# A change to a kernel

A Trainium2 kernel in raw Bass. Each change is traced through the code before it is run; then its result is given, and at the end why.

## The kernel

This version passes the check below. Parts that the changes do not touch are left out, as marked.

~~~python
from contextlib import ExitStack
import numpy as np
import concourse.bass as bass
from concourse import mybir
F32 = mybir.dt.float32
BF16 = mybir.dt.bfloat16
ALU = mybir.AluOpType
ACT = mybir.ActivationFunctionType
AX_X = mybir.AxisListType.X
P = 128
Q_PARTS = (0, 0, 1, 0, 2, 1)
K_PARTS = (0, 1, 0, 2, 0, 1)
# ... lines 13 to 18 left out
B_COLS = 640 + 8 * 128
# ... lines 20 to 36 left out
        for part in range(3):
# ... lines 38 to 42 left out
    def wait_ge(self, sem, value):
        name = sem.name
        if value > self.passed.get(name, 0):
            self.e.wait_ge(sem, value)
            self.passed[name] = value
def semaphores(nc, ctx, stage, names):
    return {n: ctx.enter_context(nc.semaphore(f"{stage}_{n}")) for n in names.split()}
class Net:
    def __init__(self, nc, ctx, B, L, D):
        self.nc, self.B, self.L, self.D = nc, B, L, D
        self.T = L // P
        sb = lambda n, s, d=F32: ctx.enter_context(nc.sbuf_tensor(n, s, d))
# ... lines 55 to 61 left out
        self.mean_var = sb("mean_var", [P, B * self.T, 2])
        self.rstd = sb("rstd", [P, B * self.T])
        self.banks = [ctx.enter_context(nc.psum_tensor(f"bank{i}", [P, 512], F32)) for i in range(8)]
        self.ident = self.cf[:, F_IDENT:F_IDENT + P]
        self.ones = self.cf[:, F_ONES:F_ONES + P]
# ... lines 67 to 81 left out
    for tt in range(2):
# ... lines 83 to 89 left out
STACK = 6 * HD
# ... lines 91 to 94 left out
    for pair in range(2):
# ... lines 96 to 101 left out
UNITS = units_of_group()
N_UNITS = len(UNITS)
# ... lines 104 to 106 left out
ATTEND = ((3,), (2,), (1, 0))
BACK_LAG = 10
TURN_SLOT = 3
S_BUFS, INV_BUFS, PROB_BUFS = 11, 3, 13
# ... lines 111 to 117 left out
def attended_by(n):
    g, u = divmod(n, N_UNITS)
    part = max(k for k, blocks in enumerate(ATTEND) for _, ib, _ in UNITS[u] if ib in blocks)
    return 3 * g + part + 1
def product(e, net, n, bank, qs, ks, rows, mask, stacks=2):
# ... lines 123 to 132 left out
def attend(e, g, part, o_bank, values_ones, prob, bufs=PROB_BUFS, stacks=2):
# ... lines 134 to 146 left out
        half, at = divmod(n, HALF_UNITS)
# ... lines 148 to 155 left out
class AttentionWeights:
    def __init__(self, net, ctx, kind, args):
        self.net, self.kind, self.args = net, kind, args
        sb = lambda n, s: ctx.enter_context(net.nc.sbuf_tensor(f"{kind}_{n}", s, F32))
        D = net.D
# ... lines 161 to 171 left out
    def load(self, q):
        a, D = self.args, self.net.D
# ... lines 174 to 190 left out
def load_start(net, ctx, x_dram, cf_dram, cb_dram, weights):
    nc = net.nc
    net.x_loaded = [ctx.enter_context(nc.semaphore(f"x{b}_loaded")) for b in range(net.B)]
    s = semaphores(nc, ctx, "start", "const_b const_f")
    with nc.sbuf_tensor("stage_b", [P, B_COLS], F32) as stage, nc.Block() as block:
# ... lines 196 to 223 left out
    g, at = divmod(n - RATIO_GROUP, N_UNITS)
    return g if at == 0 and 0 <= g < groups else None
def ratio_row_at(n, rows):
    for step, at in enumerate(RATIO_ROW):
# ... lines 228 to 243 left out
def ratio_attention(net, w):
    nc, B, L, D, T = net.nc, net.B, net.L, net.D, net.T
    halves, total = 2 * B, 2 * B * HALF_UNITS
    post = ratio_post_uses(total)
    with ExitStack() as ctx:
        s = semaphores(nc, ctx, "ratio", RATIO_SEMS)
        sb = lambda n, sh, d=F32: ctx.enter_context(nc.sbuf_tensor(f"ratio_{n}", sh, d))
        qs = sb("q_stack", [P, 2, HALF, L], BF16)
        ks = sb("k_stack", [P, 2, HALF, L], BF16)
        xnT = sb("xn_T", [P, 2, L])
        xn = sb("xn", [P, 2, D])
# ... lines 255 to 268 left out
        sq = sb("squares", [P, 2, L])
# ... lines 270 to 275 left out
        bk = net.banks
        den_bank, dot_banks, exp_banks, o_bank, prep_bank, post_bank = bk[0], bk[1:3], bk[3:5], bk[5], bk[6], bk[7]
        sides = "qk"
        gathered = lambda half: (s[f"gathered{half % 2}"], 16 * 14 * (half // 2 + 1))
        def pe(q):
            e = q.e
            def turn_x(b, pair):
                use = ratio_prep(b, f"x{pair}")
                q.wait_ge(s["xn"], 2 * b + pair + 1)
                q.wait_ge(s["prep_read"], use - 1)
                turn_blocks(e, prep_bank, lambda t: xn[:, t % 2, :], pair, net.ident).then_inc(s["prep_filled"])
# ... lines 287 to 372 left out
            for n in range(total + 2 * HALF_UNITS):
# ... lines 374 to 390 left out
                g, part = divmod(n - BACK_LAG - N_UNITS, N_UNITS)
# ... lines 392 to 396 left out
        def act(q):
            e = q.e
            def inverse_root(n):
                wd = width(UNITS[n % N_UNITS])
                to = inv[:, n % INV_BUFS, 0:wd]
# ... lines 402 to 418 left out
            def keep_x(b, pair):
                q.wait_ge(s["prep_filled"], ratio_prep(b, f"x{pair}"))
                e.activation(xnT[:, :, pair * 256:(pair + 1) * 256],
                             prep_bank[:, :].rearrange("p (c t) -> p c t", c=2), ACT.Copy).then_inc(s["prep_read"])
# ... lines 423 to 465 left out
        def dve(q):
            e = q.e
            def normal(b, pair):
                q.wait_ge(net.x_loaded[b], 16)
                q.wait_ge(s["rstd"], b + 1)
                q.wait_ge(s["bn_aggr"], b + 1)
                q.wait_ge(s["prep_filled"], ratio_prep(b, "x0") if pair else ratio_prep(b - 1, "x1") if b else 0)
                for tt in range(2):
                    t = b * T + 2 * pair + tt
                    i = e.tensor_scalar(xn[:, tt, :], net.x[:, t, :], net.mean_var[:, t, 0:1],
                                        net.rstd[:, t:t + 1], ALU.subtract, ALU.mult)
                i.then_inc(s["xn"])
# ... lines 478 to 542 left out
            def add_row(b, pair):
                xs = net.x[:, b * T + 2 * pair:b * T + 2 * pair + 2, :]
# ... lines 545 to 560 left out
            ones = lambda stack: stack[STACK:P, :, :, :].rearrange("p s h t -> p (s h t)").bitcast(F32)
# ... lines 562 to 565 left out
            for n in range(total + 2 * HALF_UNITS):
# ... lines 567 to 584 left out
                g, part = divmod(n - BACK_LAG - N_UNITS, N_UNITS)
                if 0 <= g < total // N_UNITS and part == len(ATTEND) - 1:
                    keep_group(g)
        def pool(q):
# ... lines 589 to 595 left out
            def split_maxima(pair):
                ms = pair % M_BUFS
                part = lambda k: m_parts[:, ms, 8 * k:8 * k + 8]
# ... lines 599 to 617 left out
            ones = lambda stack: stack[STACK:P, :, :, :].rearrange("p s h t -> p (s h t)").bitcast(F32)
# ... lines 619 to 704 left out
ZEROED_LAG = 18
FOLD_PROBS = 11
STACKS, FOLDS, TURNED = 3, 8, 3
# ... lines 708 to 711 left out
    g, at = divmod(n - GROUPS_FROM, N_UNITS)
    return g if at == 0 and 0 <= g < groups else None
def row_at(n, rows):
    for step, at in enumerate(ROW_STEPS):
# ... lines 716 to 726 left out
        b, at = row_at(n, total // HALF_UNITS // 2)
# ... lines 728 to 737 left out
        half, at = divmod(n, HALF_UNITS)
# ... lines 739 to 747 left out
def zeroed_attention(net, w):
    nc, B, L, D, T = net.nc, net.B, net.L, net.D, net.T
    halves, total = 2 * B, 2 * B * HALF_UNITS
    post = fold_uses(total)
    prep = zeroed_prep_uses(B)
    with ExitStack() as ctx:
        s = semaphores(nc, ctx, "zeroed", ZEROED_SEMS)
        sb = lambda n, sh, d=F32: ctx.enter_context(nc.sbuf_tensor(f"zeroed_{n}", sh, d))
        qs = sb("q_stack", [P, STACKS, HALF, L], BF16)
        ks = sb("k_stack", [P, STACKS, HALF, L], BF16)
        xnT = sb("xn_T", [P, 2, L])
        xn = sb("xn", [P, 2, D])
# ... lines 760 to 778 left out
        bk = net.banks
        dot_banks, exp_banks, o_bank, prep_bank, post_bank = bk[0:3], bk[3:5], bk[5], bk[6], bk[7]
# ... lines 781 to 784 left out
        def pe(q):
            e = q.e
            def turn_x(b, pair):
                q.wait_ge(s["xn"], 2 * b + pair + 1)
                q.wait_ge(s["prep_read"], prep["x", b, pair] - 1)
                turn_blocks(e, prep_bank, lambda t: xn[:, t % 2, :], pair, net.ident).then_inc(s["prep_filled"])
# ... lines 791 to 839 left out
            def turn_row(b, pair):
                q.wait_ge(s["o_tok"], 4 * b + 4)
                q.wait_ge(s["post_read"], post["turned", b, pair] - 1)
                turn_blocks(e, post_bank, lambda t: o_tok[:, t, :], pair, net.ident).then_inc(s["post_filled"])
# ... lines 844 to 867 left out
            for n in range(total + 4 * HALF_UNITS):
# ... lines 869 to 883 left out
                g, part = divmod(n - ZEROED_LAG - N_UNITS, N_UNITS)
                if 0 <= g < total // N_UNITS and part < len(ATTEND):
# ... lines 886 to 888 left out
                    attend(e, g, part, o_bank, values_ones, prob, FOLD_PROBS, STACKS).then_inc(s["attended"])
        def act(q):
            e = q.e
            def root(b):
                cols = slice(b * T, (b + 1) * T)
                q.wait_ge(s["bn_aggr"], b + 1)
                e.activation(net.rstd[:, cols], net.mean_var[:, cols, 1], ACT.Ln, bias=net.eps_ln[:, :]).then_inc(s["log_var"])
                q.wait_ge(s["log_var"], b + 1)
                e.activation(net.rstd[:, cols], net.rstd[:, cols], ACT.Exp, scale=-0.5).then_inc(s["rstd"])
            def keep_x(b, pair):
                q.wait_ge(s["prep_filled"], prep["x", b, pair])
                e.activation(xnT[:, :, pair * 256:(pair + 1) * 256],
                             prep_bank[:, :].rearrange("p (c t) -> p c t", c=2), ACT.Copy).then_inc(s["prep_read"])
            def split(half, side):
# ... lines 903 to 905 left out
                e.activation(parts[:, side, 0, :], prep_bank[:, :], ACT.Identity, bias=w.bias_qk[:, side:side + 1]).then_inc(s["hi"])
            def keep_suffix(half):
                q.wait_ge(s["prep_filled"], prep["s", half])
                q.wait_ge(s["masked_part"], 2 * (half - STACKS) + 2)
                e.activation(suffix[:, half % STACKS, :, :], prep_bank[:, :].rearrange("p (t d) -> p t d", t=T),
                             ACT.Copy).then_inc(s["prep_read"])
            def masked_weight(pair):
# ... lines 913 to 915 left out
                e.activation(c_masked[:, ms, :], neg[:, ms, :], ACT.Exp, scale=0.25).then_inc(s["c_masked"])
            def exponential(n):
# ... lines 918 to 921 left out
                e.activation(prob[:, n % FOLD_PROBS, 0:wd], exp_banks[n % 2][:, 0:wd], ACT.Exp, scale=0.25).then_inc(s["prob"])
# ... lines 923 to 932 left out
            def keep_group(g):
# ... lines 934 to 936 left out
                e.activation(o_group[:, :], o_bank[:, :], ACT.Copy).then_inc(s["o_group"])
            def keep_row(b, pair):
                q.wait_ge(s["post_filled"], post["turned", b, pair])
                e.activation(oT[:, :, :], post_bank[:, :].rearrange("p (c t) -> p c t", c=2), ACT.Copy).then_inc(s["post_read"])
# ... lines 941 to 958 left out
            for n in range(total + 4 * HALF_UNITS):
# ... lines 960 to 971 left out
                g, part = divmod(n - ZEROED_LAG - N_UNITS, N_UNITS)
                if 0 <= g < total // N_UNITS and part == len(ATTEND) - 1:
                    keep_group(g)
        def dve(q):
            e = q.e
            def normal(b, pair):
                q.wait_ge(s["rstd"], b + 1)
                q.wait_ge(s["bn_aggr"], b + 1)
                q.wait_ge(s["prep_filled"], prep["x", b, 0] if pair else prep["x", b - 1, 1] if b else 0)
                for tt in range(2):
                    t = b * T + 2 * pair + tt
                    i = e.tensor_scalar(xn[:, tt, :], net.x[:, t, :], net.mean_var[:, t, 0:1],
                                        net.rstd[:, t:t + 1], ALU.subtract, ALU.mult)
                i.then_inc(s["xn"])
            def split(half, side):
# ... lines 987 to 989 left out
                e.scalar_tensor_tensor(out=rest[:, :], in0=prep_bank[:, :], scalar=w.bias_qk[:, side:side + 1],
                                       in1=parts[:, side, 0, :], op0=ALU.add, op1=ALU.subtract).then_inc(s["prep_read"])
# ... lines 992 to 1012 left out
            def keep_maxima(pair):
                q.wait_ge(s["post_filled"], post["maxima", pair])
                q.wait_ge(*folded(pair - TURNED))
                e.tensor_copy(mT[:, pair % TURNED, :], post_bank[0:8 * FOLD_ROWS, 0:P // 2].bitcast(BF16)).then_inc(s["post_read"])
            def finish_group(g):
# ... lines 1018 to 1024 left out
                e.tensor_tensor(rec[:, :, :], view[:, :, :, HD], cnt, ALU.add).then_inc(s["den_sum"])
                e.tensor_tensor(sums, view[:, :, :, 0:HD], sums, ALU.add).then_inc(s["post_read"])
# ... lines 1027 to 1030 left out
                if b:
                    q.wait_ge(s["post_filled"], post["turned", b - 1, 1])
                e.tensor_tensor(out, sums, rec[:, :, :].unsqueeze(3).to_broadcast([P, T, GROUP, HD]), ALU.mult).then_inc(s["o_tok"])
            def add_row(b, pair):
                xs = net.x[:, b * T + 2 * pair:b * T + 2 * pair + 2, :]
                q.wait_ge(s["post_filled"], post["projected", b, pair])
                q.wait_ge(s["x_bias"], b + 1)
                e.tensor_tensor(xs, post_bank[:, :].rearrange("p (t d) -> p t d", t=2), xs, ALU.add).then_inc(s["post_read"])
# ... lines 1039 to 1075 left out
        def pool(q):
            e = q.e
            def split(half, side):
                q.wait_ge(s["mid"], 2 * half + side + 1)
                e.tensor_tensor(parts[:, side, 2, :], rest[:, :], parts[:, side, 1, :], ALU.subtract).then_inc(s["lo"])
            def masked_part(g):
# ... lines 1082 to 1084 left out
                for k in range(2):
# ... lines 1086 to 1089 left out
                    i = e.tensor_tensor(c_cnt[:, g % 2, :, 2 * k:2 * k + 2], c,
                                        net.cf[:, F_COUNT:F_COUNT + T].unsqueeze(2).to_broadcast([P, T, 2]), ALU.mult)
                i.then_inc(s["masked_part"])
            def split_maxima(pair):
                ms = pair % FOLDS
                part = lambda k: m_parts[:, pair % TURNED, 8 * k:8 * k + 8]
                q.wait_ge(s["maxima"], (pair + 1) * PAIR_UNITS)
                q.wait_ge(s["c_masked"], pair - FOLDS + 1)
                e.tensor_scalar(neg[:, ms, :], mx[:, ms, :], 0.0, -1.0, ALU.max, ALU.mult).then_inc(s["m_neg"])
# ... lines 1099 to 1103 left out
                e.tensor_copy(part(0), neg[:, ms, :]).then_inc(s["m_hi"])
                q.wait_ge(s["m_hi"], pair + 1)
                e.tensor_tensor(m_rest[:, :], neg[:, ms, :], part(0), ALU.subtract).then_inc(s["m_rest"])
                q.wait_ge(s["m_rest"], pair + 1)
                e.tensor_copy(part(1), m_rest[:, :]).then_inc(s["m_mid"])
                q.wait_ge(s["m_mid"], pair + 1)
                e.tensor_tensor(part(2), m_rest[:, :], part(1), ALU.subtract).then_inc(s["m_lo"])
            def prepare(half, at):
                if half + 2 < halves and at in Z_SPLIT_AT:
                    split(half + 2, Z_SPLIT_AT.index(at))
# ... lines 1114 to 1119 left out
            for n in range(total + 4 * HALF_UNITS):
# ... lines 1121 to 1127 left out
                if step == 0:
                    q.wait_ge(w.sem, w.loaded)
                    q.wait_ge(s["xn"], 2 * b + 2)
                    e.tensor_tensor(net.xb(b), net.xb(b), w.bias_o[:, :].unsqueeze(1).to_broadcast([P, T, D]),
                                    ALU.add).then_inc(s["x_bias"])
                g, part = divmod(n - ZEROED_LAG - N_UNITS, N_UNITS)
                if 0 <= g < total // N_UNITS and part == len(ATTEND) - 1:
                    masked_part(g)
        def sp(q):
            e = q.e
            def send_parts(half, side):
# ... lines 1139 to 1142 left out
                for part in range(3):
                    e.dma_start(part_dram[side][half % 2][part].rearrange("d h t -> h d t"),
                                parts[:, side, part, :]).then_inc(s[f"parts_{sides[side]}"], 16)
            def gather(half):
# ... lines 1147 to 1151 left out
                for stack, side, order in ((qs, 0, Q_PARTS), (ks, 1, K_PARTS)):
                    for strip, part in enumerate(order):
                        e.dma_start(stack[strip * HD:(strip + 1) * HD, dst, :, :],
                                    part_dram[side][st][part]).then_inc(sem, 16)
# ... lines 1156 to 1159 left out
            for n in range(total):
                half, at = divmod(n, HALF_UNITS)
                if half + 2 < halves:
                    if at in Z_SPLIT_AT:
                        send_parts(half + 2, Z_SPLIT_AT.index(at))
# ... lines 1165 to 1173 left out
            @block.vector
            def _(e):
                dve(Seq(e))
            @block.gpsimd
            def _(e):
                pool(Seq(e))
            @block.tensor
            def _(e):
                pe(Seq(e))
F = 1024
FC = F // P
# ... lines 1185 to 1196 stand in the diff
    nc, B, L, D, T = net.nc, net.B, net.L, net.D, net.T
    n_slots = B * FC
    PREP_AT = {"xa": 1, "xb": 2, "rank": 3}
    W_FIRST, TURNS = 17, 16
    def weight_step(n):
        b, f = divmod(n, FC)
        if b < B - 1:
            return 4 * b + f - 4 if f >= 4 else -1
        return 4 * (B - 1) + f if f < FC else -1
    order = [(0, "xa"), (0, "xb"), (0, "rank")]
    for n in range(n_slots):
        b, f = divmod(n, FC)
        for what, at in PREP_AT.items():
# ... lines 1210 to 1218 left out
    with ExitStack() as ctx:
        sb = lambda n, s, d=F32: ctx.enter_context(nc.sbuf_tensor(n, s, d))
        sems = semaphores(nc, ctx, "lowrank", """std scale xn prep_filled prep_read weights x_bias up gelu down
            rank_out post_filled post_read """ + TERNARY_SEMS)
        s = sems
        scale = sb("lowrank_x_scale", [P, B * T])
        xn = sb("lowrank_xn", [P, 2, D])
        xnT = sb("lowrank_xn_T", [P, 2, 2, L])
        hidden = sb("lowrank_hidden", [P, H_BUFS, L])
        u1 = sb("lowrank_u1", [P, 2, RANK])
        v1 = sb("lowrank_v1", [RANK, F])
        u2 = sb("lowrank_u2", [P, FC, RANK])
        v2 = sb("lowrank_v2_twice", [P, D])
        b1 = sb("lowrank_b1", [P, FC])
        b2 = sb("lowrank_b2", [P, D])
        rank_in = sb("lowrank_rank_in", [RANK, 2, L])
        rank_sums = sb("lowrank_rank_out", [P, 2, L])
        n_w = F * D // P
# ... lines 1237 to 1240 left out
        bk = net.banks
        h_banks, prep_bank, post_bank, down_banks = bk[0:2], bk[2], bk[3], bk[4:8]
        loaded = 16 * 7
        turns = [(0, row, col) for col in range(2) for row in range(0, 8, 2)] + [(1, 0, col) for col in range(8)]
        def pe(q):
            e = q.e
            def turn_x(b, pair):
                q.wait_ge(s["xn"], 2 * b + pair + 1)
                q.wait_ge(s["prep_read"], prep[b, ("xa", "xb")[pair]] - 1)
                turn_blocks(e, prep_bank, lambda t: xn[:, t % 2, :], pair, net.ident).then_inc(s["prep_filled"])
            def rank(b):
                q.wait_ge(s["weights"], loaded)
                q.wait_ge(s["prep_read"], prep[b, "rank"] - 1)
                for c in range(2):
                    i = e.matmul(prep_bank[0:RANK, :], u1[:, c, :], xnT[:, b % 2, c, :], start=(c == 0), stop=(c == 1))
                i.then_inc(s["prep_filled"])
            def prepare(b, f):
                if f in (1, 2):
                    turn_x(b, f - 1)
                if f == 3:
                    rank(b)
            def quantise(step):
                if step in (5, 10):
                    k = step // 10
                    q.wait_ge(s["w_abs_row"], k + 1)
                    q.wait_ge(s["prep_read"], prep["sum", k] - 1)
# ... lines 1267 to 1273 stand in the diff
                        i = e.transpose(prep_bank[:, j * P:(j + 1) * P],
                                        w_pos[:, k, (row + j) * cols + col * P:(row + j) * cols + (col + 1) * P], net.ident)
                    i.then_inc(s["prep_filled"])
            def up(n):
                b, f = divmod(n, FC)
                q.wait_ge(s["prep_read"], prep[b, "rank"])
                q.wait_ge(s["gelu"], n - 1)
                e.matmul(h_banks[n % 2][:, :], v1[:, f * P:(f + 1) * P], rank_in[:, b % 2, :],
                         start=True, stop=True).then_inc(s["up"])
            def down(n):
                b, f = divmod(n, FC)
                q.wait_ge(s["gelu"], n + 1)
                q.wait_ge(s["rank_out"], b - 3)
                for k in range(2):
                    i = e.matmul(down_banks[b % 4][k * RANK:(k + 1) * RANK, :], u2[:, f - 1 + k, :],
                                 hidden[:, (n - 1 + k) % H_BUFS, :], start=(f == 1), stop=(f == FC - 1), skip_group_check=True)
                i.then_inc(s["down"])
            def out(b, pair):
                q.wait_ge(s["rank_out"], b + 1)
                q.wait_ge(s["post_read"], post(b, pair) - 1)
                for tt in range(2):
                    t = 2 * pair + tt
                    i = e.matmul(post_bank[:, tt * D:(tt + 1) * D], rank_sums[:, b % 2, t * P:(t + 1) * P], v2[:, :],
# ... lines 1297 to 1300 left out
            for n in range(n_slots + FC):
                b, f = divmod(n, FC)
                if n < n_slots:
                    up(n)
                m = n - DOWN_LAG
                if 0 <= m < n_slots and m % 2:
                    down(m)
                if b + 1 < B:
                    prepare(b + 1, f)
                if n < n_slots:
# ... lines 1311 to 1313 left out
        def act(q):
            e = q.e
            e.activation(scale[:, :], net.mean_var[:, :, 1], ACT.Sqrt, bias=net.eps_ln[:, :]).then_inc(s["std"])
            for n in range(n_slots):
                b, f = divmod(n, FC)
                q.wait_ge(s["weights"], loaded)
                q.wait_ge(s["up"], n + 1)
                q.wait_ge(s["down"], (n - H_BUFS) // 2 + 1)
                e.activation(hidden[:, n % H_BUFS, :], h_banks[n % 2][:, :], ACT.Gelu_apprx_tanh,
                             bias=b1[:, f:f + 1]).then_inc(s["gelu"])
                step = weight_step(n) - W_FIRST
                if 0 <= step < TURNS:
                    k, row, col = turns[step]
                    q.wait_ge(s["prep_filled"], prep["turn", step])
                    dst = (ternary.up, ternary.down)[k]
                    e.activation(dst[:, col, row * P:(row + 2) * P], prep_bank[:, 0:2 * P], ACT.Copy).then_inc(s["prep_read"])
        def dve(q):
            e = q.e
            def normal(b, pair):
                q.wait_ge(s["scale"], 1)
                q.wait_ge(s["prep_filled"], prep[b, "xa"] if pair else prep[b - 1, "xb"] if b else 0)
                for tt in range(2):
                    t = b * T + 2 * pair + tt
                    i = e.tensor_scalar(xn[:, tt, :], net.x[:, t, :], net.mean_var[:, t, 0:1], scale[:, t:t + 1],
                                        ALU.subtract, ALU.mult)
                i.then_inc(s["xn"])
            def keep_x(b, pair):
                q.wait_ge(s["prep_filled"], prep[b, ("xa", "xb")[pair]])
                if b >= 2:
                    q.wait_ge(s["prep_read"], prep[b - 2, "rank"])
                e.tensor_copy(xnT[:, b % 2, :, pair * 256:(pair + 1) * 256],
                              prep_bank[:, :].rearrange("p (c t) -> p c t", c=2)).then_inc(s["prep_read"])
            def keep_rank(b):
                q.wait_ge(s["prep_filled"], prep[b, "rank"])
                q.wait_ge(s["up"], (b - 1) * FC)
                e.tensor_copy(rank_in[:, b % 2, :], prep_bank[0:RANK, :]).then_inc(s["prep_read"])
            def prepare(b, f):
                if f in (1, 2):
                    keep_x(b, f - 1)
                if f < 2:
                    normal(b, f)
                if f == 3:
                    keep_rank(b)
            def quantise(step):
                if step in (1, 3):
                    k = step // 2
                    q.wait_ge(s[("up_loaded", "down_loaded")[k]], 16)
                    e.scalar_tensor_tensor(out=w_pos[:, k, :], in0=w_loaded[:, k, :], scalar=-1.0, in1=w_loaded[:, k, :],
                                           op0=ALU.mult, op1=ALU.max).then_inc(s["w_abs"])
                if step in (2, 4):
                    k = step // 2 - 1
                    q.wait_ge(s["w_abs"], k + 1)
                    e.tensor_reduce(w_th[:, k, 0:1], w_pos[:, k, :], AX_X, ALU.add).then_inc(s["w_abs_row"])
                if step in (5, 10):
                    k = step // 10
                    q.wait_ge(s["prep_filled"], prep["sum", k])
                    e.tensor_scalar(w_th[:, k, 1:2], prep_bank[:, 0:1], 1.0 / (F * D), 0.5, ALU.mult, ALU.mult).then_inc(s["prep_read"])
                    q.wait_ge(s["prep_read"], prep["sum", k])
                    e.tensor_scalar(w_th[:, k, 2:3], w_th[:, k, 1:2], -1.0, None, ALU.mult).then_inc(s["neg_threshold"])
            def keep_sums(b):
                q.wait_ge(s["down"], 4 * b + 4)
                q.wait_ge(s["post_filled"], 2 * (b - 1))
                e.tensor_copy(rank_sums[:, b % 2, :], down_banks[b % 4][:, :]).then_inc(s["rank_out"])
            def add(b, pair):
                xs = net.x[:, b * T + 2 * pair:b * T + 2 * pair + 2, :]
                q.wait_ge(s["post_filled"], post(b, pair))
                q.wait_ge(s["x_bias"], b + 1)
                e.tensor_tensor(xs, post_bank[:, :].rearrange("p (t d) -> p t d", t=2), xs, ALU.add).then_inc(s["post_read"])
            zeroed.zero(q)
            q.wait_ge(s["std"], 1)
            e.reciprocal(scale[:, :], scale[:, :]).then_inc(s["scale"])
            for f in range(4):
                prepare(0, f)
            for n in range(n_slots + FC):
                b, f = divmod(n, FC)
                if b + 1 < B:
                    prepare(b + 1, f)
                if n < n_slots:
# ... lines 1392 to 1394 left out
                if b and f in (4, 5):
                    add(b - 1, f - 4)
        def pool(q):
            e = q.e
            def bias(b):
                q.wait_ge(s["weights"], loaded)
                q.wait_ge(s["xn"], 2 * b + 2)
                e.tensor_tensor(net.xb(b), net.xb(b), b2[:, :].unsqueeze(1).to_broadcast([P, T, D]), ALU.add).then_inc(s["x_bias"])
            def quantise(step):
                k, i = divmod(step - 5, 5)
                if k not in (0, 1):
                    return
                w, pos, neg = w_loaded[:, k, :], w_pos[:, k, :], w_neg[:, k, :]
                if i == 0:
                    q.wait_ge(s["prep_read"], prep["sum", k])
                    e.tensor_scalar(pos, w, w_th[:, k, 1:2], None, ALU.is_gt).then_inc(s["w_above"])
                    q.wait_ge(s["neg_threshold"], k + 1)
                    e.tensor_scalar(neg, w, w_th[:, k, 2:3], None, ALU.is_lt).then_inc(s["w_below"])
                if i == 2:
# ... lines 1414 to 1425 stand in the diff
                if b + 1 < B and f == 3:
                    bias(b + 1)
                quantise(weight_step(n))
        def sp(q):
            e = q.e
            e.dma_start(u1[:, :, :], args["U1"].rearrange("(c p) r -> p c r", p=P)).then_inc(s["weights"], 16)
            e.dma_start(v1[:, :], args["V1"]).then_inc(s["weights"], 16)
            e.dma_start(u2[:, :, :], args["U2"].rearrange("(f p) r -> p f r", p=P)).then_inc(s["weights"], 16)
            for k in range(2):
                e.dma_start(v2[k * RANK:(k + 1) * RANK, :], args["V2"]).then_inc(s["weights"], 16)
            e.dma_start(b1[:, :], args["b1"].rearrange("(f p) -> p f", p=P), allow_slow_non_contiguous=True).then_inc(s["weights"], 16)
            e.dma_start(b2[:, :], args["b2"].partition_broadcast(P)).then_inc(s["weights"], 16)
            for k, (name, rows) in enumerate((("w_up", 8), ("w_down", 2))):
                e.dma_start(w_loaded[:, k, :].rearrange("p (g n) -> p g n", g=rows),
                            ternary.args[name].rearrange("(g p) n -> p g n", p=P)).then_inc(s[("up_loaded", "down_loaded")[k]], 16)
            zeroed.load(q)
        with nc.Block() as block:
            @block.sync
            def _(e):
                sp(Seq(e))
            @block.scalar
            def _(e):
                act(Seq(e))
            @block.vector
            def _(e):
                dve(Seq(e))
            @block.gpsimd
            def _(e):
                pool(Seq(e))
# ... lines 1455 to 1506 stand in the diff
            turn_x(0, 1)
            for n in range(n_slots + FC):
# ... lines 1509 to 1575 stand in the diff
            q.wait_ge(s["scale"], 1)
            e.tensor_tensor(rms[:, :], rms[:, :], scale[:, :], ALU.mult).then_inc(s["rms"])
            q.wait_ge(s["rms"], 1)
            e.tensor_scalar(rms[:, :], rms[:, :], 1e-8, None, ALU.add).then_inc(s["rms"])
            q.wait_ge(s["rms"], 2)
# ... lines 1581 to 1605 stand in the diff
                        q.wait_ge(s["h_summed"], summed(n) - 1)
                    e.tensor_tensor(total[:, b % 2, :], total[:, b % 2, :], sq[:, n % 2, :], ALU.add).then_inc(s["h_summed"])
# ... lines 1608 to 1614 stand in the diff
        with nc.Block() as block:
            @block.sync
            def _(e):
                sp(Seq(e))
            @block.scalar
            def _(e):
                act(Seq(e))
            @block.vector
            def _(e):
                dve(Seq(e))
            @block.gpsimd
# ... lines 1626 to 1630 left out
def two_layer_kernel(nc, a, out):
    B, L, D = a["L0_attn_x"].shape
    with ExitStack() as ctx:
        net = Net(nc, ctx, B, L, D)
# ... lines 1635 to 1640 left out
        ternary = TernaryWeights(net, ctx, {k: a[f"L1_ffn_{k}"] for k in ("w_up", "w_down")})
        zeroed = AttentionWeights(net, ctx, "zeroed", {
            "w_in": a["L1_attn_Wqkv"], "b_in": a["L1_attn_bqkv"],
            "w_o": a["L1_attn_Wr"], "b_o": a["L1_attn_br"]})
        lowrank_feed_forward(net, {k: a[f"L0_ffn_{k}"] for k in ("U1", "V1", "b1", "U2", "V2", "b2")}, ternary, zeroed)
        zeroed_attention(net, zeroed)
        ternary_feed_forward(net, ternary, out)
# ... lines 1648 to 1664 left out
~~~

## The check

Each version is built for the chip and then run in the instruction-level simulator with its race detector on. The run must end, and the outputs must be finite and agree with the reference within bounds. A version can fail by a data race, a semaphore race, a deadlock, NaN or inf, wrong values, a read of memory that it has not written, or a refusal by the build. The simulator fills memory that was never written with NaN and refuses most reads of bytes that still belong to an earlier tile. The race detector takes semaphore waits and drains, with what follows from them, as order. Queue order serves between TensorE's matmuls and transposes, except in the row-tile case below; on another engine it does not order a compute instruction's write after an earlier compute instruction's read, whatever the distance. It also counts as data races, when nothing orders them, two engines on one PSUM bank and 32-partition quadrant, reads included; two matmuls from different row tiles of one tiling mode into one bank and quadrant; and two Pool instructions in which different Q7 cores both read or both write the same 16 partitions, the cores being counted from each operand's start partition. A wait on an engine's compute instruction covers its earlier compute instructions. Most reads of SBUF or PSUM bytes last written under another tensor's name are refused, padding included.

## Change 1, to the kernel above

~~~diff
--- before.py
+++ after.py
@@ -1185,12 +1185,11 @@
 RANK = 64
 DOWN_LAG = 2
 H_BUFS = 4
-TERNARY_SEMS = """up_loaded down_loaded w_abs w_abs_row w_abs_sum threshold neg_threshold w_above w_below w_t
-    w_t_less w_q"""
+TERNARY_SEMS = "up_loaded down_loaded w_abs w_abs_row neg_threshold w_above w_below w_t"
 class TernaryWeights:
     def __init__(self, net, ctx, args):
         self.net, self.args = net, args
-        sb = lambda n, s: ctx.enter_context(net.nc.sbuf_tensor(f"ternary_{n}", s, F32))
+        sb = lambda n, s: ctx.enter_context(net.nc.sbuf_tensor(f"ternary_{n}", s, BF16))
         self.up = sb("w_up_T", [P, 2, F])
         self.down = sb("w_down_T", [P, FC, net.D])
 def lowrank_feed_forward(net, args, ternary, zeroed):
@@ -1267,7 +1266,7 @@
                     e.matmul(prep_bank[:, 0:1], net.ones, w_th[:, k, 0:1], start=True, stop=True).then_inc(s["prep_filled"])
                 if W_FIRST <= step < W_FIRST + TURNS:
                     k, row, col = turns[step - W_FIRST]
-                    q.wait_ge(s["w_q"], k + 1)
+                    q.wait_ge(s["w_t"], k + 1)
                     q.wait_ge(s["prep_read"], prep["turn", step - W_FIRST] - 1)
                     cols = (2, 8)[k] * P
                     for j in range(2):
@@ -1414,12 +1413,6 @@
                     q.wait_ge(s["w_above"], k + 1)
                     q.wait_ge(s["w_below"], k + 1)
                     e.tensor_tensor(pos, pos, neg, ALU.subtract).then_inc(s["w_t"])
-                if i == 3:
-                    q.wait_ge(s["w_t"], k + 1)
-                    e.tensor_tensor(pos, pos, w, ALU.subtract).then_inc(s["w_t_less"])
-                if i == 4:
-                    q.wait_ge(s["w_t_less"], k + 1)
-                    e.tensor_tensor(pos, pos, w, ALU.add).then_inc(s["w_q"])
             bias(0)
             for n in range(n_slots):
                 b, f = divmod(n, FC)
@@ -1455,52 +1448,65 @@
             @block.tensor
             def _(e):
                 pe(Seq(e))
+T_LAG = 3
+H_BANKS = 3
+T_XN_AT, T_TURN_AT, T_SPLIT_AT, T_SUMS_AT, T_SCALE_AT, T_FINISH_AT = (0, 2), (1, 4), (2, 5), 5, 5, 6
 def ternary_feed_forward(net, ternary, result):
     nc, B, L, D, T = net.nc, net.B, net.L, net.D, net.T
     n_slots = B * FC
     with ExitStack() as ctx:
         sb = lambda n, s, d=F32: ctx.enter_context(nc.sbuf_tensor(f"ternary_{n}", s, d))
-        s = semaphores(nc, ctx, "ternary", """std scale rms xn turned xnT up gelu h_squared h_summed down h_rows h_rms
-            h_rms_eps h_scale x_added stored""")
+        s = semaphores(nc, ctx, "ternary", """std scale rms xn turned x_hi x_rest x_mid x_lo up gelu h_hi h_squared h_rest h_mid h_lo
+            h_summed down h_rows h_rms h_rms_eps h_scale x_added stored""")
+        added = lambda b: T * (b + 1)
         scale = sb("x_scale", [P, B * T])
         rms = sb("x_rms", [P, B * T])
         xn = sb("xn", [P, 2, D])
-        xnT = sb("xn_T", [P, 2, 2, L])
-        hidden = sb("hidden", [P, H_BUFS, L])
+        x_parts = sb("x_parts", [P, 2, 3, 2, L], BF16)
+        x_rest = sb("x_rest", [P, 2, L // 2])
+        h_parts = sb("h_parts", [P, H_BUFS, 3, L], BF16)
+        h_rest = sb("h_rest", [P, 2, L])
         sq = sb("squares", [P, 2, L])
         total = sb("square_sum", [P, 2, L])
         hs = sb("h_scale", [P, 2, T])
         bk = net.banks
-        h_banks, prep_bank, post_bank, down_banks = bk[0:2], bk[2], bk[3], bk[4:8]
+        h_banks, prep_bank, down_banks = bk[0:3], bk[3], bk[4:8]
         summed = lambda n: (n // FC) * (FC - 1) + n % FC
         def pe(q):
             e = q.e
             def turn_x(b, pair):
                 q.wait_ge(s["xn"], 2 * b + pair + 1)
-                q.wait_ge(s["xnT"], 2 * b + pair)
+                q.wait_ge(s["x_rest"], 2 * b + pair)
+                if pair == 0:
+                    q.wait_ge(s["h_rms"], b - 1)
                 turn_blocks(e, prep_bank, lambda t: xn[:, t % 2, :], pair, net.ident).then_inc(s["turned"])
             def up(n):
                 b, f = divmod(n, FC)
-                q.wait_ge(s["xnT"], 2 * b + 2)
-                q.wait_ge(s["gelu"], n - 1)
+                q.wait_ge(s["x_lo"], 2 * b + 2)
+                q.wait_ge(s["h_rest"], n - H_BANKS + 1)
                 for c in range(2):
-                    i = e.matmul(h_banks[n % 2][:, :], ternary.up[:, c, f * P:(f + 1) * P], xnT[:, b % 2, c, :],
-                                 start=(c == 0), stop=(c == 1))
+                    for part in range(3):
+                        i = e.matmul(h_banks[n % H_BANKS][:, :], ternary.up[:, c, f * P:(f + 1) * P], x_parts[:, b % 2, part, c, :],
+                                     start=(c == 0 and part == 0), stop=(c == 1 and part == 2))
                 i.then_inc(s["up"])
             def down(n):
                 b, f = divmod(n, FC)
                 banks = down_banks[2 * (b % 2):2 * (b % 2) + 2]
-                q.wait_ge(s["gelu"], n + 1)
-                q.wait_ge(s["x_added"], b - 1)
+                q.wait_ge(s["h_lo"], n + 1)
+                q.wait_ge(s["x_added"], added(b - 2) if b >= 2 else 0)
                 for t in range(T):
-                    i = e.matmul(banks[t // 2][:, (t % 2) * D:(t % 2 + 1) * D], hidden[:, n % H_BUFS, t * P:(t + 1) * P],
-                                 ternary.down[:, f, :], start=(f == 0 and t % 2 == 0), stop=(f == FC - 1), skip_group_check=True)
+                    for part in range(3):
+                        i = e.matmul(banks[t // 2][:, (t % 2) * D:(t % 2 + 1) * D],
+                                     h_parts[:, n % H_BUFS, part, t * P:(t + 1) * P], ternary.down[:, f, :],
+                                     start=(f == 0 and t % 2 == 0 and part == 0), stop=(f == FC - 1 and part == 2),
+                                     skip_group_check=True)
                 i.then_inc(s["down"])
             def row_sums(b):
                 q.wait_ge(s["h_summed"], (b + 1) * (FC - 1))
                 q.wait_ge(s["h_rms"], b)
+                q.wait_ge(s["x_rest"], min(2 * (b + 2), 2 * B))
                 for t in range(T):
-                    i = e.matmul(post_bank[:, t:t + 1], total[:, b % 2, t * P:(t + 1) * P], net.ones[:, 0:1],
+                    i = e.matmul(prep_bank[:, t:t + 1], total[:, b % 2, t * P:(t + 1) * P], net.ones[:, 0:1],
                                  start=True, stop=True)
                 i.then_inc(s["h_rows"])
             turn_x(0, 0)
@@ -1509,67 +1515,93 @@
                 b, f = divmod(n, FC)
                 if n < n_slots:
                     up(n)
-                if 0 <= n - DOWN_LAG < n_slots:
-                    down(n - DOWN_LAG)
-                if b + 1 < B and f in (1, 2):
-                    turn_x(b + 1, f - 1)
-                if b and f == 2:
+                if 0 <= n - T_LAG < n_slots:
+                    down(n - T_LAG)
+                if b + 1 < B and f in T_TURN_AT:
+                    turn_x(b + 1, T_TURN_AT.index(f))
+                if b and f == T_SUMS_AT:
                     row_sums(b - 1)
         def act(q):
             e = q.e
+            def keep_x(b, pair):
+                q.wait_ge(s["turned"], 2 * b + pair + 1)
+                q.wait_ge(s["up"], (b - 1) * FC)
+                e.activation(x_parts[:, b % 2, 0, :, pair * 256:(pair + 1) * 256],
+                             prep_bank[:, :].rearrange("p (c t) -> p c t", c=2), ACT.Copy).then_inc(s["x_hi"])
+            def gelu(n):
+                q.wait_ge(s["up"], n + 1)
+                e.activation(h_banks[n % H_BANKS][:, :], h_banks[n % H_BANKS][:, :], ACT.Gelu).then_inc(s["gelu"])
+            def high_part(n):
+                q.wait_ge(s["gelu"], n + 1)
+                q.wait_ge(s["down"], n - H_BUFS + 1)
+                e.activation(h_parts[:, n % H_BUFS, 0, :], h_banks[n % H_BANKS][:, :], ACT.Copy).then_inc(s["h_hi"])
+            def square(n):
+                b, f = divmod(n, FC)
+                to = sq[:, n % 2, :]
+                if f == 0:
+                    q.wait_ge(s["h_rows"], b - 1)
+                    to = total[:, b % 2, :]
+                else:
+                    used = n - 4 if f == 2 else n - 2
+                    if used > 0:
+                        q.wait_ge(s["h_summed"], summed(used))
+                e.activation(to, h_banks[n % H_BANKS][:, :], ACT.Square).then_inc(s["h_squared"])
             e.activation(scale[:, :], net.mean_var[:, :, 1], ACT.Sqrt, bias=net.eps_ln[:, :]).then_inc(s["std"])
             e.activation(rms[:, :], net.mean_var[:, :, 1], ACT.Sqrt).then_inc(s["std"])
+            keep_x(0, 0)
+            keep_x(0, 1)
             for n in range(n_slots + FC):
                 b, f = divmod(n, FC)
                 if n < n_slots:
-                    q.wait_ge(s["up"], n + 1)
-                    q.wait_ge(s["down"], n - H_BUFS + 1)
-                    q.wait_ge(s["h_squared"], n - H_BUFS + 1)
-                    e.activation(hidden[:, n % H_BUFS, :], h_banks[n % 2][:, :], ACT.Gelu).then_inc(s["gelu"])
-                if b and f == 3:
+                    gelu(n)
+                    high_part(n)
+                    square(n)
+                if b + 1 < B and f in T_TURN_AT:
+                    keep_x(b + 1, T_TURN_AT.index(f))
+                if b and f == T_SCALE_AT:
                     q.wait_ge(s["h_rows"], b)
-                    q.wait_ge(s["x_added"], b - 2)
-                    e.activation(hs[:, (b - 1) % 2, :], post_bank[:, 0:T], ACT.Sqrt, scale=1.0 / F).then_inc(s["h_rms"])
+                    q.wait_ge(s["x_added"], added(b - 3) if b >= 3 else 0)
+                    e.activation(hs[:, (b - 1) % 2, :], prep_bank[:, 0:T], ACT.Sqrt, scale=1.0 / F).then_inc(s["h_rms"])
         def dve(q):
             e = q.e
-            def normal(b, pair):
-                q.wait_ge(s["scale"], 2)
-                q.wait_ge(s["turned"], 2 * b + pair)
-                for tt in range(2):
-                    t = b * T + 2 * pair + tt
-                    i = e.tensor_scalar(xn[:, tt, :], net.x[:, t, :], net.mean_var[:, t, 0:1], scale[:, t:t + 1],
-                                        ALU.subtract, ALU.mult)
-                i.then_inc(s["xn"])
-            def keep_x(b, pair):
-                q.wait_ge(s["turned"], 2 * b + pair + 1)
+            def split_x(b, pair):
+                at = 2 * b + pair
+                part = lambda k: x_parts[:, b % 2, k, :, pair * 256:(pair + 1) * 256]
+                q.wait_ge(s["x_hi"], at + 1)
                 q.wait_ge(s["up"], (b - 1) * FC)
-                e.tensor_copy(xnT[:, b % 2, :, pair * 256:(pair + 1) * 256],
-                              prep_bank[:, :].rearrange("p (c t) -> p c t", c=2)).then_inc(s["xnT"])
-            def square(n):
-                b, f = divmod(n, FC)
-                h = hidden[:, n % H_BUFS, :]
-                q.wait_ge(s["gelu"], n + 1)
-                if f == 0:
-                    q.wait_ge(s["h_rows"], b - 1)
-                    e.tensor_tensor(total[:, b % 2, :], h, h, ALU.mult).then_inc(s["h_squared"])
-                    return
-                used = n - 4 if f == 2 else n - 2
-                if used > 0:
-                    q.wait_ge(s["h_summed"], summed(used))
-                e.tensor_tensor(sq[:, n % 2, :], h, h, ALU.mult).then_inc(s["h_squared"])
-            def finish(b):
+                q.wait_ge(s["x_lo"], at)
+                e.tensor_tensor(x_rest[:, :, :], prep_bank[:, :].rearrange("p (c t) -> p c t", c=2), part(0),
+                                ALU.subtract).then_inc(s["x_rest"])
+                q.wait_ge(s["x_rest"], at + 1)
+                e.tensor_copy(part(1), x_rest[:, :, :]).then_inc(s["x_mid"])
+                q.wait_ge(s["x_mid"], at + 1)
+                e.tensor_tensor(part(2), x_rest[:, :, :], part(1), ALU.subtract).then_inc(s["x_lo"])
+            def split_rest(n):
+                q.wait_ge(s["h_hi"], n + 1)
+                q.wait_ge(s["h_squared"], n + 1)
+                q.wait_ge(s["h_lo"], n - 1)
+                e.tensor_tensor(h_rest[:, n % 2, :], h_banks[n % H_BANKS][:, :], h_parts[:, n % H_BUFS, 0, :],
+                                ALU.subtract).then_inc(s["h_rest"])
+            def split_mid(n):
+                q.wait_ge(s["h_rest"], n + 1)
+                q.wait_ge(s["down"], n - H_BUFS + 1)
+                e.tensor_copy(h_parts[:, n % H_BUFS, 1, :], h_rest[:, n % 2, :]).then_inc(s["h_mid"])
+            def split_low(n):
+                q.wait_ge(s["h_mid"], n + 1)
+                e.tensor_tensor(h_parts[:, n % H_BUFS, 2, :], h_rest[:, n % 2, :], h_parts[:, n % H_BUFS, 1, :],
+                                ALU.subtract).then_inc(s["h_lo"])
+            def hidden_scale(b):
                 out = hs[:, b % 2, :]
                 q.wait_ge(s["h_rms"], b + 1)
                 e.tensor_scalar(out, out, 1e-8, None, ALU.add).then_inc(s["h_rms_eps"])
                 q.wait_ge(s["h_rms_eps"], b + 1)
                 e.reciprocal(out, out).then_inc(s["h_scale"])
+            def finish(b, t):
+                xs = net.x[:, b * T + t, :]
                 q.wait_ge(s["h_scale"], b + 1)
                 q.wait_ge(s["down"], (b + 1) * FC)
-                for t in range(T):
-                    xs = net.x[:, b * T + t, :]
-                    i = e.scalar_tensor_tensor(out=xs, in0=down_banks[2 * (b % 2) + t // 2][:, (t % 2) * D:(t % 2 + 1) * D],
-                                               scalar=hs[:, b % 2, t:t + 1], in1=xs, op0=ALU.mult, op1=ALU.add)
-                i.then_inc(s["x_added"])
+                e.scalar_tensor_tensor(out=xs, in0=down_banks[2 * (b % 2) + t // 2][:, (t % 2) * D:(t % 2 + 1) * D],
+                                       scalar=hs[:, b % 2, t:t + 1], in1=xs, op0=ALU.mult, op1=ALU.add).then_inc(s["x_added"])
             q.wait_ge(s["std"], 1)
             e.reciprocal(scale[:, :], scale[:, :]).then_inc(s["scale"])
             q.wait_ge(s["std"], 2)
@@ -1581,25 +1613,39 @@
             e.reciprocal(rms[:, :], rms[:, :]).then_inc(s["rms"])
             q.wait_ge(s["rms"], 3)
             e.tensor_tensor(scale[:, :], scale[:, :], rms[:, :], ALU.mult).then_inc(s["scale"])
-            normal(0, 0)
-            keep_x(0, 0)
-            normal(0, 1)
-            keep_x(0, 1)
-            for n in range(n_slots + FC):
+            for pair in range(2):
+                split_x(0, pair)
+            for n in range(n_slots + 2 * FC):
                 b, f = divmod(n, FC)
                 if n < n_slots:
-                    square(n)
-                if b + 1 < B:
-                    if f in (1, 2):
-                        keep_x(b + 1, f - 1)
-                    if f < 2:
-                        normal(b + 1, f)
-                if b and f == 3:
-                    finish(b - 1)
+                    split_rest(n)
+                if 0 <= n - 1 < n_slots:
+                    split_low(n - 1)
+                if n < n_slots:
+                    split_mid(n)
+                if b + 1 < B and f in T_SPLIT_AT:
+                    split_x(b + 1, T_SPLIT_AT.index(f))
+                if 0 < b <= B and f == T_SCALE_AT:
+                    hidden_scale(b - 1)
+                done, t = divmod(n - FC - T_FINISH_AT, FC)
+                if 0 <= done < B and t < T:
+                    finish(done, t)
         def pool(q):
             e = q.e
+            def normal(b, pair):
+                q.wait_ge(s["scale"], 2)
+                q.wait_ge(s["turned"], 2 * b + pair)
+                for tt in range(2):
+                    t = b * T + 2 * pair + tt
+                    i = e.tensor_scalar(xn[:, tt, :], net.x[:, t, :], net.mean_var[:, t, 0:1], scale[:, t:t + 1],
+                                        ALU.subtract, ALU.mult)
+                i.then_inc(s["xn"])
+            normal(0, 0)
+            normal(0, 1)
             for n in range(n_slots):
                 b, f = divmod(n, FC)
+                if b + 1 < B and f in T_XN_AT:
+                    normal(b + 1, T_XN_AT.index(f))
                 if f:
                     q.wait_ge(s["h_squared"], n + 1)
                     if f > 1:
@@ -1608,7 +1654,7 @@
         def sp(q):
             e = q.e
             for b in range(B):
-                q.wait_ge(s["x_added"], b + 1)
+                q.wait_ge(s["x_added"], added(b))
                 e.dma_start(result[b].rearrange("(t p) d -> p t d", p=P), net.xb(b)).then_inc(s["stored"], 16)
             q.wait_ge(s["stored"], 16 * B)
             e.nop()
~~~

### Trace

1. The diff, hunk by hunk.
   - `TERNARY_SEMS`: drops w_abs_sum, threshold, w_t_less and w_q. `TernaryWeights` tiles become BF16.
   - lowrank `pe.quantise`: the turns wait on `w_t` instead of `w_q`. lowrank `pool.quantise`: steps i == 3 and i == 4 are removed.
   - Constants T_LAG, H_BANKS and the T_*_AT slots are added.
   - ternary stage, buffers: x_parts, x_rest, h_parts and h_rest replace xnT and hidden. There are three h_banks (0 to 2), prep_bank is bank 3, and post_bank is gone.
   - ternary `pe`: three bf16 products per product, and `row_sums` writes prep_bank.
   - ternary `act`: keep_x, in-place GELU in PSUM, high_part, square, and the sqrt from prep_bank.
   - ternary `dve`: split_x, split_rest/mid/low, hidden_scale, and finish per t. `pool`: normal moves here. `sp`: waits on `added(b)`.

2. Weights. Do the printed lines still use a dropped semaphore? The printed uses are up_loaded, down_loaded, w_abs, w_abs_row, neg_threshold, w_above, w_below and w_t; all remain. `pos` is final after `.then_inc(s["w_t"])`, and the transposes wait `s["w_t"], k + 1`. The values are -1, 0 and 1, exact in bf16, and w_pos stays F32 for the transpose. The removed pair subtracted and re-added w, which alters only rounding. This closes.

3. Operands. `up` multiplies bf16 stationary and moving operands into one 512-column fp32 bank. `down` does the same with 256 columns. ScalarE writes GELU to PSUM as fp32, which the Trainium skill's PSUM page allows. `split_rest` takes one PSUM and one SBUF input. Pool's `normal` touches only SBUF. All are legal.

4. Accumulation flags. `up` starts at c = 0, part 0 only. In `down`, t = 0 part 0 starts bank 0 of the pair. t = 1 part 0 has no start, finds its bits cleared, and overwrites; parts 1 and 2 add. t = 2 starts the other bank. The PSUM page gives exactly this behaviour. This closes.

5. h_banks. For n = 0: up(0), then gelu(0), high_part(0), square(0) on ScalarE, then split_rest(0) on `h_hi` ≥ 1 and `h_squared` ≥ 1. up(3) waits `h_rest` ≥ 3 - 3 + 1 = 1, so it follows the last read of bank 0. Does square(0) read GELU's result in order? high_part waited `gelu` ≥ 1 on the same engine before it. This closes.

6. h_parts and h_rest. For n = 4: high_part(4) waits `down` ≥ 1, set by down(0), which waited `h_lo` ≥ 1; that covers split_rest(0), split_mid(0) and split_low(0). split_mid(4) waits `down` ≥ 1 as well. For h_rest, split_rest(2) waits `h_lo` ≥ 1, from split_low(0), issued in trip 1 before it. These close.

7. Start of the x path. normal(0,0) sets xn 1; turn_x(0,0) sets turned 1; keep_x(0,0) sets x_hi 1; split_x(0,0) sets x_rest 1. normal(0,1) waits turned ≥ 1, and turn_x(0,1) waits xn ≥ 2 and x_rest ≥ 1. up(0) waits x_lo ≥ 2. No cycle here. In block 0, n = 1 issues turn_x(1,0), which needs xn ≥ 3 (Pool, n = 0), x_rest ≥ 2 and h_rms ≥ 0: met. n = 4 issues turn_x(1,1), needing xn ≥ 4 (Pool, n = 2) and x_rest ≥ 3 (VectorE, n = 2): met.

8. Block 1 on TensorE. At n = 9, b = 1 and f = 1 is in T_TURN_AT = (1, 4), so the call is turn_x(2, 0). Its added lines are `if pair == 0:` and `q.wait_ge(s["h_rms"], b - 1)`, with b = 2: h_rms ≥ 1. Who raises h_rms to 1? Only ScalarE, at `if b and f == T_SCALE_AT`, that is n = 13, after `q.wait_ge(s["h_rows"], b)` with b = 1. Who raises h_rows to 1? Only row_sums(0), called at `if b and f == T_SUMS_AT: row_sums(b - 1)`, with T_SUMS_AT = 5: n = 13 on TensorE. That is four trips behind the wait on the same in-order instruction stream. No earlier call to row_sums exists, since b = 0 is excluded and n = 8 to 12 have f below 5. So TensorE waits at n = 9 for something that only its own n = 13 would start.

9. Does turn_x(2, 0) occur at all? It needs `b + 1 < B` with b = 1, so B ≥ 3. B is not printed as a number, but the lowrank stage fixes a bound: the turns need weight_step up to W_FIRST + TURNS - 1 = 32. The largest step is 4(B - 1) + 7, which reaches 32 only for B ≥ 8 (B = 7 gives 31). The passing kernel quantises all 16 turns before use, so B ≥ 8 and the call is made.

10. Could Seq skip the wait? It skips only when value ≤ passed; for h_rms the earlier values on TensorE are -1 and 0 from turn_x, so 1 is emitted. Could ScalarE get past another way? Its n = 13 iteration needs up(13), also behind the blocked turn. VectorE stalls on x_hi at split_x(2, 0), n = 10, and sync stalls on x_added ≥ added(0) = 4. Nothing frees TensorE.

11. row_sums itself. row_sums(0) at n = 13 waits x_rest ≥ min(4, 2B) = 4, while turn_x(2, 0) and turn_x(2, 1) would have been issued before it, with their reads finishing at x_rest 6. So this wait too assumes row_sums(b - 1) comes before turn_x(b + 1). As placed, it would leave prep_bank reads by ScalarE and VectorE unordered against TensorE's write. It lies behind the block and is never reached.

12. Remaining places, before n = 9. `square` for n = 8 has `h_rows` ≥ 0 and takes total slot 1. sq slot reuse for f = 2 uses n - 4, which matches because f = 0 goes to total. Pool's sums wait `h_squared` ≥ n + 1. prep_bank passes in order from TensorE (`turned`) to ScalarE (`x_hi`) to VectorE (`x_rest`) and back. No earlier race appears. finish(0, t) starts only at n = 14.

13. Weighing. The weight, split, bank and accumulation changes hold. The certain fault, on every schedule, is turn_x(2, 0) at n = 9 waiting on h_rms ≥ 1, which depends on row_sums(0) at n = 13 of the same queue. The possible race in step 11 sits behind it. The forecast is a hang in the ternary stage.

Verdict before the run: it deadlocks (chance of passing: 3 in 100).

### Result

The version deadlocked.

~~~text
DeadlockException: Deadlock detected!
simulate(): machine quiescent with 44 timeline(s) still parked — deadlock:
  core 0 I-51648: parked on SemWait { wait: SyncWait { sync_type: semaphore, id: 252, ant_name: Some("ternary_x_added"), wait_mode: sem_ge_imm, wait_value: Some(4), wait_reg: None }, receive_overhead_ns: 0 }
  core 0 I-51756: parked on SemWait { wait: SyncWait { sync_type: semaphore, id: 234, ant_name: Some("ternary_turned"), wait_mode: sem_ge_imm, wait_value: Some(5), wait_reg: None }, receive_overhead_ns: 8 }
  core 0 I-52778: parked on SemWait { wait: SyncWait { sync_type: semaphore, id: 241, ant_name: Some("ternary_h_hi"), wait_mode: sem_ge_imm, wait_value: Some(11), wait_reg: None }, receive_overhead_ns: 11 }
  core 0 I-54235: parked on SemWait { wait: SyncWait { sync_type: semaphore, id: 234, ant_name: Some("ternary_turned"), wait_mode: sem_ge_imm, wait_value: Some(5), wait_reg: None }, receive_overhead_ns: 35 }
  core 0 I-54801: parked on SemWait { wait: SyncWait { sync_type: semaphore, id: 249, ant_name: Some("ternary_h_rms"), wait_mode: sem_ge_imm, wait_value: Some(1), wait_reg: None }, receive_overhead_ns: 29 }
[cut]
~~~

## Trying a fix

Steps 8 and 11 found it: `ternary_h_rms` parked at 1 is turn_x(2, 0); the others, such as `ternary_turned` at 5, follow. Both prep_bank counts must match the issued order: `h_rms` one block lower, `x_rest` one block higher. The slots and the bank stay.

~~~diff
--- before.py
+++ after.py
@@ -1479,5 +1479,5 @@
                 q.wait_ge(s["x_rest"], 2 * b + pair)
                 if pair == 0:
-                    q.wait_ge(s["h_rms"], b - 1)
+                    q.wait_ge(s["h_rms"], b - 2)
                 turn_blocks(e, prep_bank, lambda t: xn[:, t % 2, :], pair, net.ident).then_inc(s["turned"])
             def up(n):
@@ -1505,5 +1505,5 @@
                 q.wait_ge(s["h_summed"], (b + 1) * (FC - 1))
                 q.wait_ge(s["h_rms"], b)
-                q.wait_ge(s["x_rest"], min(2 * (b + 2), 2 * B))
+                q.wait_ge(s["x_rest"], min(2 * (b + 3), 2 * B))
                 for t in range(T):
                     i = e.matmul(prep_bank[:, t:t + 1], total[:, b % 2, t * P:(t + 1) * P], net.ones[:, 0:1],
~~~

turn_x(b, 0) now follows the square root of row_sums(b - 3), the last one issued before it. row_sums(0) at n = 13 waits `x_rest` ≥ 6, raised by split_x(2, 1), whose turn was issued at n = 12, so no cycle arises. At the end 2B caps the count. No buffer is added. The remaining risk is a race or a value error in later blocks that the hang hid; the printed waits show none. Chance of passing: 88 in 100.

The patched version passed the check.

The run confirms that the hang is gone and that no race or wrong value showed behind it; the patched version was not run on a chip. The patch cures the fault: each new count matches the issue order, and neither asks for more order than the shared bank needs. It gives up no part of the change. The `x_rest` line was not tested alone, so the run does not prove that hunk by itself. The printed lines show no other place to mend.

## Why change 1 failed

The rule comes from the code: TensorE's instruction stream cannot reach a later item while an earlier wait is unmet, so a wait there must not need an increment that depends, directly or through other engines, on a later item of the same stream. A second rule holds for `prep_bank`: each new write must be ordered after the reads of the write issued last.

Before the change `row_sums` wrote `post_bank` and `turn_x` wrote `prep_bank`, so neither had to wait for the other's readers.

A chip would hang too. The Trainium skill's page on debugging hangs lists unsatisfiable semaphore waits as a cause, and the cycle is in the code.

The trace in hindsight. The verdict before the run was right. Step 8 decided it, with step 9's bound B ≥ 8 showing that the call is made.

Step 10 is false in "VectorE stalls on x_hi at split_x(2, 0), n = 10". In trip 10 `split_rest(10)` comes first and waits `h_hi` ≥ 11. ScalarE is held in `keep_x(2, 0)` after `high_part(9)`, so `h_hi` stays at 10; the message shows that wait.

Step 11's second fault stands in the failing code, but the hang precedes it, so no run reached the race. The patched version does not have it, since `row_sums(0)` there waits for `x_rest` ≥ 6.

To carry over. When a change makes two producers on one queue share a bank, write out their issue order by trip, and check that each wait on the bank's readers counts only reads of writes already issued, and that each producer is ordered after the reads of the latest write.
